# A change to a kernel

A Trainium2 kernel in raw Bass. Each change is traced through the code before it is run; then its result is given, and at the end why.

## The inputs

From the reference program:

~~~python
kernel_name = 'mk_seq_preln_d4_jaxref_r8_d323d7'
~~~

The reference program's inputs, by name, type and shape:

~~~text
L0_attn_hidden_states: float32 [4, 512, 128]
L0_attn_Wq: float32 [128, 256]
L0_attn_Wk: float32 [128, 256]
L0_attn_Wv: float32 [128, 1024]
L0_attn_Wo: float32 [1024, 128]
L0_ffn_Wg: float32 [8, 128]
L0_ffn_W1: float32 [8, 256, 128]
L0_ffn_W2: float32 [8, 256, 128]
L0_ffn_W3: float32 [8, 128, 256]
L1_attn_kernel: float32 [3, 16, 128, 64]
L1_attn_WO: float32 [1, 1024, 128]
L1_ffn_wqkv: float32 [2, 128, 1536]
L1_ffn_q_scale: float32 [2, 64]
L1_ffn_k_scale: float32 [2, 64]
L1_ffn_wo: float32 [2, 512, 128]
L1_ffn_ln_g: float32 [2, 128]
L1_ffn_ln_b: float32 [2, 128]
L1_ffn_w1: float32 [2, 128, 682]
L1_ffn_b1: float32 [2, 682]
L1_ffn_w2: float32 [2, 341, 128]
L1_ffn_b2: float32 [2, 128]
L2_attn_rms_w: float32 [128]
L2_attn_W_in: float32 [128, 512]
L2_attn_conv_w: float32 [256, 4]
L2_attn_conv_b: float32 [256]
L2_attn_W_x: float32 [256, 96]
L2_attn_W_dt: float32 [64, 256]
L2_attn_b_dt: float32 [256]
L2_attn_A_log: float32 [256, 16]
L2_attn_Dp: float32 [256]
L2_attn_W_out: float32 [256, 128]
L2_attn_ln_w: float32 [128]
L2_attn_ln_b: float32 [128]
L2_ffn_W: float32 [128, 128]
L2_ffn_b: float32 [128]
L2_ffn_lora_down: float32 [4, 100]
L2_ffn_lora_up: float32 [50, 4]
L2_ffn_down_aux: float32 [100, 128]
L2_ffn_up_aux: float32 [128, 50]
L3_attn_Wq: float32 [128, 128]
L3_attn_Wk: float32 [128, 128]
L3_attn_Wv: float32 [128, 128]
L3_attn_Wbeta: float32 [128, 16]
L3_attn_b_beta: float32 [16]
L3_attn_Wo: float32 [128, 128]
L3_attn_b_o: float32 [128]
L3_attn_ln_g: float32 [128]
L3_attn_ln_b: float32 [128]
L3_ffn_gate_w: float32 [128, 8]
L3_ffn_gate_b: float32 [8]
L3_ffn_w1: float32 [8, 128, 1024]
L3_ffn_b1: float32 [8, 1024]
L3_ffn_w2: float32 [8, 512, 128]
L3_ffn_b2: float32 [8, 128]
~~~

## The kernel

This version passes the check below. Parts that the changes do not touch are left out, as marked.

~~~python
from contextlib import ExitStack, contextmanager
import numpy as np
import concourse.bass as bass
from concourse import mybir
F32 = mybir.dt.float32
BF16 = mybir.dt.bfloat16
ALU = mybir.AluOpType
ACT = mybir.ActivationFunctionType
AX = mybir.AxisListType
P = 128
BATCH, S = 4, 512
GROUP = 2
NT = S // P
EPS = 1e-5
EXPLN = "natural_log_exp_and_others"
L0H, L0F, HD = 16, 16, 64
EXPERTS = 8
LH, LD, WIN = 8, 64, 64
HID = 341
HT = [(0, 128), (128, 128), (256, HID - 256)]
DEPTH, ED, NS, RANK, TAPS = 6, 256, 16, 64, 4
ET = ED // P
NGR = 4
# ... lines 24 to 63 left out
def route_tensor_logits(pe, k, s, c, w_gate):
    for t in range(NT):
        mm = pe.matmul(k.ps[:, c, EXPERTS * t:EXPERTS * (t + 1)], k.xn[:, c, P * t:P * (t + 1)], w_gate[:, :],
                       start=True, stop=True)
    mm.then_inc(s["logits_ps"], 1)
def route_tensor_turn(pe, k, s, c):
    pe.wait_ge(s["gate_tm"], c + 1)
    for t in range(NT):
        mm = pe.transpose(k.ps[0:EXPERTS, 2 + c, P * t:P * (t + 1)], k.gates[:, c, t, :], k.ident[:, :])
# ... lines 73 to 106 left out
def stage_load(nc, k, g, x_dram):
    with Stage(nc, "x_in x_turned x_sb") as s:
        with nc.Block() as block:
# ... lines 110 to 114 left out
            def _(pe):
                pe.wait_ge(s["x_in"], 16)
                for c in range(GROUP):
                    for t in range(NT):
                        mm = pe.transpose(k.ps[:, c, P * t:P * (t + 1)], k.tok[:, c, t, :], k.ident[:, :])
# ... lines 120 to 125 left out
def stage_taylor(nc, k, w):
    WIDE = [S - P * t for t in range(NT)]
# ... lines 128 to 131 left out
    with ExitStack() as mem, Stage(nc, LN_SEMS + "zeroed wts mask_v ones_v mask_rdy proj_ps proj_act proj_dve scored squared "
                                   "masked y_ps z_log z_rec normed out_ps x_new") as s:
        sb = lambda n, sh: mem.enter_context(nc.sbuf_tensor(n, sh, F32))
# ... lines 135 to 142 left out
        ps = k.ps
        with nc.Block() as block:
# ... lines 145 to 163 left out
            def _(pe):
                ln_tensor(pe, k, s, k.x)
                pe.wait_ge(s["wts"], 64)
                def scores(i):
                    h = i % L0H
                    if i >= 2:
                        pe.wait_ge(s["squared"], 3 * (i - 1))
                    m, r = h // 4, 32 * (h % 4)
                    for t in range(NT):
                        bank, col = 3 * (i % 2) + min(t, 2), (WIDE[2] if t == 3 else 0)
                        mm = pe.matmul(ps[:, bank, col:col + WIDE[t]], kt[r:r + 32, m, P * t:P * (t + 1)],
                                       qt[r:r + 32, m, P * t:S], start=True, stop=True)
                        if t != 2:
                            mm.then_inc(s["scored"], 1)
                def values(i):
# ... lines 179 to 182 left out
                    for t in range(NT):
                        mm = pe.matmul(ps[:, 6 + i % 2, P * t:S], v[:, t, h // 2, h % 2:h % 2 + 2, :],
                                       a[:, i % 2, OFF[t]:OFF[t] + WIDE[t]], start=(t == 0), stop=(t == NT - 1))
                    mm.then_inc(s["y_ps"], 1)
                for c in range(GROUP):
# ... lines 188 to 211 left out
                    for t in range(L0H // 2):
                        mm = pe.matmul(ps[:, 5, :], wo[:, t, :], o[:, t, :], start=(t == 0), stop=(t == L0H // 2 - 1))
# ... lines 214 to 249 left out
            def _(dve):
                ln_vector(dve, k, s, k.x, k.xn)
                for c in range(GROUP):
# ... lines 253 to 261 left out
                    def weights(i):
                        dve.wait_ge(s["squared"], 3 * (i + 1))
                        dve.scalar_tensor_tensor(a[:, i % 2, :], a[:, i % 2, :], 1.0, mask[:, :],
                                                 ALU.add, ALU.mult).then_inc(s["masked"], 1)
                    def normalise(i):
                        r = HD * (i % 2)
                        dve.wait_ge(s["z_rec"], i + 1)
                        dve.tensor_tensor(o[r:r + HD, (i % L0H) // 2, :], ps[r:r + HD, 6 + i % 2, :],
                                          rz[HD - r:P - r, i % 2, :], ALU.mult).then_inc(s["normed"], 1)
                    weights(c * L0H)
                    for h in range(L0H):
# ... lines 273 to 275 left out
                        normalise(i)
                    dve.wait_ge(s["out_ps"], c + 1)
                    dve.tensor_tensor(k.x[:, c, :], k.x[:, c, :], ps[:, 5, :], ALU.add).then_inc(s["x_new"], 1)
def stage_moe(nc, k, name, w_gate_d, gate_b_d, wa_d, wb_d, wc_d, FT, ba_d=None, bb_d=None, bc_d=None):
    STEPS = EXPERTS * FT
    biased = ba_d is not None
    with ExitStack() as mem, Stage(nc, LN_SEMS + ROUTE_SEMS + "wg_in wab_in wc_in hid_ps silu_sb half_sb hid_sb down_ps x_new") as s:
        sb = lambda n, sh: mem.enter_context(nc.sbuf_tensor(name + n, sh, F32))
# ... lines 284 to 295 left out
        ps = k.ps
        WG_DMAS = 5 if biased else 1
        with nc.Block() as block:
            @block.sync
            def _(sp):
                sp.dma_start(wg[:, :], w_gate_d).then_inc(s["wg_in"], 16)
                if biased:
                    sp.dma_start(gb[:, :], gate_b_d[None, :].to_broadcast([P, EXPERTS])).then_inc(s["wg_in"], 16)
# ... lines 304 to 311 left out
            def _(pe):
# ... lines 313 to 321 left out
                def up(i):
# ... lines 323 to 325 left out
                    if f == 0:
                        if i >= 2 * FT:
                            pe.wait_ge(s["hid_sb"], i - FT)
                        pe.matmul(ps[:, 4 + (i // FT) % 2, :], k.ident[0:EXPERTS, e, None].to_broadcast([EXPERTS, P]),
# ... lines 330 to 336 left out
                def down(i):
# ... lines 338 to 340 left out
                    pe.wait_ge(s["hid_sb"], i + 1)
                    pe.matmul(ps[:, 6 + c, :], wc[:, e, f, :], hid[:, i % 2, :],
                              start=(not biased and i % STEPS == 0), stop=(i % STEPS == STEPS - 1)).then_inc(s["down_ps"], 1)
# ... lines 344 to 349 left out
            def _(act):
                act.preload_act_table_set(EXPLN)
# ... lines 352 to 354 left out
                for i in range(GROUP * STEPS):
                    e, f = i % STEPS // FT, i % FT
                    act.wait_ge(s["hid_ps"], i + 1)
                    if i >= 2:
                        act.wait_ge(s["hid_sb"], i - 1)
# ... lines 360 to 362 left out
            def _(dve):
# ... lines 364 to 369 left out
                for i in range(GROUP * STEPS):
                    c, e, f = i // STEPS, i % STEPS // FT, i % FT
                    dve.wait_ge(s["silu_sb"], i + 1)
                    if biased:
                        dve.scalar_tensor_tensor(sg[:, i % 2, :], ps[:, 2 * (i % 2) + 1, :], bb[:, e, f:f + 1],
                                                 sg[:, i % 2, :], ALU.add, ALU.mult).then_inc(s["half_sb"], 1)
                    else:
                        dve.tensor_tensor(sg[:, i % 2, :], sg[:, i % 2, :], ps[:, 2 * (i % 2) + 1, :],
                                          ALU.mult).then_inc(s["half_sb"], 1)
                    dve.wait_ge(s["half_sb"], i + 1)
                    if i >= 2:
                        dve.wait_ge(s["down_ps"], i - 1)
                    dve.tensor_tensor(hid[:, i % 2, :], sg[:, i % 2, :], ps[:, 4 + (i // FT) % 2, :],
                                      ALU.mult).then_inc(s["hid_sb"], 1)
                    if i % STEPS == 0 and c > 0:
                        dve.wait_ge(s["down_ps"], c * STEPS)
                        dve.tensor_tensor(k.x[:, c - 1, :], k.x[:, c - 1, :], ps[:, 6 + c - 1, :], ALU.add).then_inc(s["x_new"], 1)
                dve.wait_ge(s["down_ps"], GROUP * STEPS)
                dve.tensor_tensor(k.x[:, GROUP - 1, :], k.x[:, GROUP - 1, :], ps[:, 6 + GROUP - 1, :], ALU.add).then_inc(s["x_new"], 1)
def stage_softmax(nc, k, w):
    H, PAIRS = 16, 8
    SCALE = 1.0 / (HD * HD * H)
    UNITS = GROUP * H * 2
    UPC = H * 2
    with ExitStack() as mem, Stage(nc, LN_SEMS + "wts ones_v q_ps k_ps q_sb k_sb v_ps v_act v_dve s_ps rowmax negmax exp_sb rowinv "
                                   "p_sb pt_ps pt_act pt_dve y_ps y_sb out_ps x_new") as s:
        sb = lambda n, sh: mem.enter_context(nc.sbuf_tensor(n, sh, F32))
# ... lines 397 to 401 left out
        mx, nm, rs, ri = [sb(n, [P, 2, 2]) for n in ("s_mx", "s_nm", "s_rs", "s_ri")]
        o = sb("s_o", [P, PAIRS, S])
        ps = k.ps
        with nc.Block() as block:
# ... lines 406 to 414 left out
            def _(pool):
                pool.memset(v[:, :, :, 1, :], 1.0).then_inc(s["ones_v"], 1)
                for n in range(UNITS):
                    pool.wait_ge(s["rowinv"], n + 1)
                    pool.tensor_tensor(pr[:, n % 2, :, :], pr[:, n % 2, :, :], ri[:, n % 2, :, None].to_broadcast([P, 2, S]),
                                       ALU.mult).then_inc(s["p_sb"], 1)
            @block.tensor
            def _(pe):
# ... lines 423 to 449 left out
                def scores(n):
                    g, j, u = n // 4, n // 2 % 2, n % 2
                    if n % 4 == 0:
                        pe.wait_ge(s["q_sb"], g + 1)
                        pe.wait_ge(s["k_sb"], g + 1)
                    if n >= 2:
                        pe.wait_ge(s["exp_sb"], 2 * (n - 1))
                    for r in range(2):
                        tile = 2 * u + r
                        mm = pe.matmul(ps[:, 2 * (n % 2) + r, :], q[HD * j:HD * (j + 1), g % 2, P * tile:P * (tile + 1)],
                                       kk[HD * j:HD * (j + 1), g % 2, :], start=True, stop=True)
                    mm.then_inc(s["s_ps"], 1)
                def turn(n):
                    pe.wait_ge(s["p_sb"], n + 1)
                    if n >= 1:
                        pe.wait_ge(s["pt_act"], n)
                        pe.wait_ge(s["pt_dve"], n)
                    for t in range(NT):
                        for r in range(2):
                            mm = pe.transpose(ps[:, 4 + t // 2, 2 * P * (t % 2) + P * r:2 * P * (t % 2) + P * (r + 1)],
                                              pr[:, n % 2, r, P * t:P * (t + 1)], k.ident[:, :])
                    mm.then_inc(s["pt_ps"], 1)
                def outputs(n):
# ... lines 473 to 481 left out
                    for t in range(NT):
                        mm = pe.matmul(ps[:, 6, 2 * P * (n % 2):2 * P * (n % 2 + 1)], v[:, t, h // 2, h % 2:h % 2 + 2, :],
                                       pt[:, n % 2, t, :], start=(t == 0), stop=(t == NT - 1))
                    mm.then_inc(s["y_ps"], 1)
                def project_out(c):
                    pe.wait_ge(s["y_sb"], (c + 1) * UPC)
                    for p in range(PAIRS):
                        mm = pe.matmul(ps[:, 6, :], wo[:, p, :], o[:, p, :], start=(p == 0), stop=(p == PAIRS - 1))
                    mm.then_inc(s["out_ps"], 1)
                    pe.wait_ge(s["x_new"], c + 1)
                project(0, "q")
                project(0, "k")
                scores(0)
                scores(1)
                for n in range(UNITS):
# ... lines 497 to 502 left out
                    turn(n)
                    if n + 2 < UNITS:
                        scores(n + 2)
# ... lines 506 to 509 left out
            def _(act):
                act.preload_act_table_set(EXPLN)
                ln_scalar(act, k, s)
                def q_out(g):
                    act.wait_ge(s["q_ps"], g + 1)
                    act.activation(q[:, g % 2, :], ps[:, 7, :], ACT.Copy).then_inc(s["q_sb"], 1)
                def exps(n):
                    act.wait_ge(s["negmax"], n + 1)
                    if n >= 2:
                        act.wait_ge(s["pt_ps"], n - 1)
                    for r in range(2):
                        act.activation(pr[:, n % 2, r, :], ps[:, 2 * (n % 2) + r, :], ACT.Exp, bias=nm[:, n % 2, r:r + 1],
                                       scale=SCALE, accum_out=rs[:, n % 2, r:r + 1]).then_inc(s["exp_sb"], 1)
                q_out(0)
                exps(0)
                for n in range(UNITS):
# ... lines 526 to 531 left out
                    act.wait_ge(s["pt_ps"], n + 1)
                    if n >= 2:
                        act.wait_ge(s["y_ps"], n - 1)
                    act.activation(flat(pt[:, n % 2, 0:2, :]), ps[:, 4, :], ACT.Copy).then_inc(s["pt_act"], 1)
                    if n % UPC == 0:
                        for t in range(NT):
                            act.wait_ge(s["v_ps"], n // UPC * 2 * NT + 2 * t + 1)
                            act.activation(v[:, t, 0:4, 0:3:2, :], ps[:, 6, :].rearrange("p (a b e) -> p a b e", b=2, e=HD),
                                           ACT.Copy).then_inc(s["v_act"], 1)
            @block.vector
            def _(dve):
# ... lines 543 to 546 left out
                def row_max(n):
                    dve.wait_ge(s["s_ps"], n + 1)
                    if n >= 2:
                        dve.wait_ge(s["exp_sb"], 2 * (n - 1))
                    dve.tensor_reduce(mx[:, n % 2, :], ps[:, 2 * (n % 2):2 * (n % 2) + 2, :], AX.X, ALU.max).then_inc(s["rowmax"], 1)
                    dve.wait_ge(s["rowmax"], n + 1)
                    dve.tensor_scalar(nm[:, n % 2, :], mx[:, n % 2, :], -SCALE, None, ALU.mult).then_inc(s["negmax"], 1)
                def row_inv(n):
                    dve.wait_ge(s["exp_sb"], 2 * (n + 1))
                    if n >= 2:
                        dve.wait_ge(s["p_sb"], n - 1)
                    dve.reciprocal(ri[:, n % 2, :], rs[:, n % 2, :]).then_inc(s["rowinv"], 1)
# ... lines 559 to 562 left out
                for n in range(UNITS):
# ... lines 564 to 567 left out
                    dve.wait_ge(s["pt_ps"], n + 1)
# ... lines 569 to 577 left out
                               .then_inc(s["v_dve"], 1)
                    h, u = n // 2 % H, n % 2
                    r = HD * (h % 2)
                    dve.wait_ge(s["y_ps"], n + 1)
                    dve.tensor_copy(o[r:r + HD, h // 2, 2 * P * u:2 * P * (u + 1)], ps[r:r + HD, 6, 2 * P * u:2 * P * (u + 1)])\
                       .then_inc(s["y_sb"], 1)
                    if n % UPC == UPC - 1:
                        c = n // UPC
                        dve.wait_ge(s["out_ps"], c + 1)
                        dve.tensor_tensor(k.x[:, c, :], k.x[:, c, :], ps[:, 6, :], ALU.add).then_inc(s["x_new"], 1)
def stage_local(nc, k, w, wl, layer):
    HPAIRS = LH // 2
    BACK = WIN
    KW = P + BACK
    QK_SCALE = 8.0
    TILES = 2 * HPAIRS
    last = layer == 1
    with ExitStack() as mem, Stage(nc, (LN_SEMS if layer == 0 else "ln_mean ln_xc ln_sq ln_var ln_log ln_rstd xn_ready ") +
                                   "padded masked_rdy folded shifted v_ps v_act v_dve qk_ps sq_sb cos_sb sin_sb raw_sb norm_ps ss_sb "
                                   "root_sb rn_sb bc_ps qk_sb s_ps s_sb rowmax centred exp_sb rowsum rowinv p_sb pt_ps pta_sb ptb_sb "
                                   "o_ps o_sb out_ps y_new shifted2 hn_pre hn_sb up_ps gelu_sb hid_sb down_ps y_end x_new") as s:
        sb = lambda n, sh: mem.enter_context(nc.sbuf_tensor(n + str(layer), sh, F32))
        hs = sb("c_hs", [P, GROUP, BACK + S])
        v = sb("c_v", [P, NT + 1, HPAIRS, 3, LD])
        qq, kp = sb("c_q", [P, HPAIRS, S]), sb("c_k", [P, HPAIRS, BACK + S])
        raw = sb("c_raw", [P, TILES, S])
        sq, sinp = sb("c_sq", [P, 2, S]), sb("c_sin", [P, 2, S])
# ... lines 605 to 612 stand in the diff
        ps, y = k.ps, k.y
        with nc.Block() as block:
            @block.gpsimd
            def _(pool):
                pool.memset(hs[:, :, :], 0.0).then_inc(s["padded"], 1)
                pool.memset(kp[:, :, :], 0.0).then_inc(s["padded"], 1)
                pool.memset(v[:, NT, :, :, :], 0.0).then_inc(s["padded"], 1)
                pool.memset(v[:, 0:NT, :, 1, :], 1.0).then_inc(s["padded"], 1)
                pool.memset(mask[:, :, :], 0.0).then_inc(s["padded"], 1)
                pool.wait_ge(s["padded"], 5)
                pool.affine_select(out=mask[:, :, :], in_=mask[:, :, :], compare_op=ALU.is_ge, fill=-1e30, base=0,
                                   pattern=[[0, NT], [1, KW]], channel_multiplier=-1).then_inc(s["masked_rdy"], 1)
                pool.wait_ge(s["masked_rdy"], 1)
                pool.affine_select(out=mask[:, :, :], in_=mask[:, :, :], compare_op=ALU.is_ge, fill=-1e30, base=WIN,
                                   pattern=[[0, NT], [-1, KW]], channel_multiplier=1).then_inc(s["masked_rdy"], 1)
                pool.wait_ge(s["masked_rdy"], 2)
                pool.affine_select(out=mask[:, 0, :], in_=mask[:, 0, :], compare_op=ALU.is_ge, fill=-1e30, base=-BACK,
                                   pattern=[[1, KW]], channel_multiplier=0).then_inc(s["masked_rdy"], 1)
                for n in range(4):
                    pool.tensor_scalar(tab[:, n, :], k.rot[:, n, :], wl.scales[:, n:n + 1], None, ALU.mult).then_inc(s["folded"], 1)
                pool.wait_ge(s["folded"], 4)
                for c in range(GROUP):
                    if layer == 0:
                        pool.wait_ge(s["xn_ready"], c + 1)
                    pool.tensor_copy(hs[0:64, c, BACK:BACK + S], y[0:64, c, :]).then_inc(s["shifted"], 1)
                    pool.wait_ge(s["shifted"], 2 * c + 1)
                    pool.tensor_copy(hs[64:P, c, BACK + 1:BACK + S], y[64:P, c, 0:S - 1]).then_inc(s["shifted"], 1)
                    pool.wait_ge(s["shifted"], 2 * c + 2)
                for c in range(GROUP):
                    for m in range(TILES):
                        i = c * TILES + m
                        pool.wait_ge(s["sin_sb"], i + 1)
                        if m == 0 and c > 0:
                            pool.wait_ge(s["qk_sb"], c * TILES)
                        pool.tensor_tensor(raw[:, m, :], raw[:, m, :], sinp[:, i % 2, :], ALU.add).then_inc(s["raw_sb"], 1)
# ... lines 648 to 660 stand in the diff
                    pool.wait_ge(s["shifted2"], 2 * c + 2)
            @block.tensor
            def _(pe):
                if layer == 0:
                    ln_tensor(pe, k, s, k.x)
                pe.wait_ge(s["padded"], 5)
                pe.wait_ge(k.w_local, wl.dmas)
                for c in range(GROUP):
                    pe.wait_ge(s["shifted"], 2 * (c + 1))
                    if c > 0:
                        pe.wait_ge(s["y_new"], c)
                    for t in range(NT + 1):
                        rows = P if t < NT else BACK
                        pe.matmul(ps[0:rows, t, :], hs[:, c, P * t:P * t + rows], wl.v[:, :], start=True, stop=True).then_inc(s["v_ps"], 1)
                    for m in range(TILES):
                        i = c * TILES + m
# ... lines 677 to 683 left out
                        pe.matmul(ps[:, b, :], wl.qk[:, P * m:P * (m + 1)], hs[:, c, BACK:BACK + S], start=True, stop=True)
                        pe.matmul(ps[:, b + 1, :], wl.qkr[:, P * m:P * (m + 1)], hs[:, c, BACK:BACK + S], start=True,
# ... lines 686 to 692 left out
                    pe.matmul(ps[0:2 * TILES, 5, :], k.head_sel[:, TILES - 1, :], sq[:, i % 2, :], start=False,
                              stop=True).then_inc(s["norm_ps"], 1)
                    pe.wait_ge(s["rn_sb"], c + 1)
                    for m in range(TILES):
                        i = c * TILES + m
                        if m >= 2:
                            pe.wait_ge(s["qk_sb"], i - 1)
                        pe.matmul(ps[:, 6 + m % 2, :], k.head_sel_t[:, m, :], rn[:, 1, :], start=True, stop=True).then_inc(s["bc_ps"], 1)
                    pe.wait_ge(s["qk_sb"], (c + 1) * TILES)
                    def scores(h):
                        i = c * LH + h
                        m, r = h // 2, LD * (h % 2)
                        if h >= 2:
                            pe.wait_ge(s["s_sb"], i - 1)
                        for t in range(NT):
                            mm = pe.matmul(ps[:, 2 * (i % 2) + t // 2, KW * (t % 2):KW * (t % 2 + 1)],
# ... lines 709 to 727 stand in the diff
                            pe.wait_ge(s["o_sb"], i - 1)
                        for t in range(NT):
                            vv = v[:, t, h // 2, h % 2:h % 2 + 2, :]
                            pe.matmul(ps[:, 6 + i % 2, P * t:P * (t + 1)], vv, pta[:, i % 2, P * t:P * (t + 1)], start=True, stop=False)
# ... lines 732 to 737 stand in the diff
                    mm.then_inc(s["out_ps"], 1)
                base = GROUP if layer == 0 else 0
                for c in range(GROUP):
                    pe.wait_ge(s["shifted2"], 2 * (c + 1))
                    pe.matmul(ps[:, 6 + c, :], k.mean_mat[:, :], hs[:, c, BACK:BACK + S], start=True, stop=True).then_inc(s["ln_mean"], 1)
                for c in range(GROUP):
                    pe.wait_ge(s["ln_sq"], base + c + 1)
                    pe.matmul(ps[:, 6 + c, :], k.mean_mat[:, :], k.sq[:, c, :], start=True, stop=True).then_inc(s["ln_var"], 1)
                for c in range(GROUP):
                    pe.wait_ge(s["hn_sb"], c + 1)
                    for f, (off, n) in enumerate(HT):
                        i = c * 3 + f
                        if c == 0 and f == 0:
                            pe.wait_ge(s["y_new"], GROUP)
                        if i >= 2:
                            pe.wait_ge(s["hid_sb"], i - 1)
                        b = 2 * (i % 2)
                        pe.matmul(ps[0:n, b, :], wl.up[:, off:off + n], hn[:, c, :], start=True, stop=True)
                        pe.matmul(ps[0:n, b + 1, :], wl.up[:, HID + off:HID + off + n], hn[:, c, :], start=True,
                                  stop=True).then_inc(s["up_ps"], 1)
                    for f, (off, n) in enumerate(HT):
                        pe.wait_ge(s["hid_sb"], c * 3 + f + 1)
                        mm = pe.matmul(ps[:, 4 + c, :], wl.down[0:n, f, :], hid[0:n, f, :], start=(f == 0), stop=(f == 2))
                    mm.then_inc(s["down_ps"], 1)
            @block.scalar
            def _(act):
                act.preload_act_table_set(EXPLN)
                if layer == 0:
                    ln_scalar(act, k, s)
                for c in range(GROUP):
                    for n in range(0, NT + 1, 2):
                        rows = P if n < NT else BACK
                        act.wait_ge(s["v_ps"], c * (NT + 1) + n + 1)
                        act.activation(v[0:rows, n, :, 0:3:2, :], ps[0:rows, n, :].rearrange("p (a b e) -> p a b e", b=2, e=LD),
                                       ACT.Copy).then_inc(s["v_act"], 1)
                    for m in range(TILES):
                        i = c * TILES + m
                        act.wait_ge(s["cos_sb"], i + 1)
                        if i >= 2:
                            act.wait_ge(s["norm_ps"], i - 1)
                        act.activation(sq[:, i % 2, :], ps[:, 2 * (m % 2), :], ACT.Square).then_inc(s["sq_sb"], 1)
                    act.wait_ge(s["ss_sb"], c + 1)
                    act.activation(rn[:, 0, :], rn[:, 0, :], ACT.Sqrt).then_inc(s["root_sb"], 1)
# ... lines 781 to 787 stand in the diff
                for c in range(GROUP):
                    act.wait_ge(s["ln_xc"], base + c + 1)
                    act.activation(k.sq[:, c, :], k.xc[:, c, :], ACT.Square).then_inc(s["ln_sq"], 1)
                for c in range(GROUP):
                    act.wait_ge(s["ln_var"], base + c + 1)
                    act.activation(k.sq[:, c, :], ps[:, 6 + c, :], ACT.Ln, bias=k.eps[:, 0:1]).then_inc(s["ln_log"], 1)
                    act.wait_ge(s["ln_log"], base + c + 1)
                    act.activation(k.sq[:, c, :], k.sq[:, c, :], ACT.Exp, scale=-0.5).then_inc(s["ln_rstd"], 1)
                for i in range(3 * GROUP):
                    f = i % 3
                    n = HT[f][1]
                    act.wait_ge(s["up_ps"], i + 1)
                    if i >= 2:
                        act.wait_ge(s["hid_sb"], i - 1)
                    act.activation(ge[0:n, i % 2, :], ps[0:n, 2 * (i % 2) + 1, :], ACT.Gelu,
                                   bias=wl.b1[0:n, 3 + f:4 + f]).then_inc(s["gelu_sb"], 1)
            @block.vector
            def _(dve):
                if layer == 0:
                    ln_vector(dve, k, s, k.x, y)
                dve.wait_ge(s["padded"], 5)
                for c in range(GROUP):
                    for n in range(1, NT + 1, 2):
                        dve.wait_ge(s["v_ps"], c * (NT + 1) + n + 1)
                        dve.tensor_copy(v[:, n, :, 0:3:2, :], ps[:, n, :].rearrange("p (a b e) -> p a b e", b=2, e=LD))\
                           .then_inc(s["v_dve"], 1)
                    for m in range(TILES):
# ... lines 815 to 820 left out
                        kind = 2 * (m >= HPAIRS)
                        dve.tensor_tensor(raw[:, m, :], ps[:, 2 * (m % 2), :], tab[:, kind, :], ALU.mult).then_inc(s["cos_sb"], 1)
                        dve.tensor_tensor(sinp[:, i % 2, :], ps[:, 2 * (m % 2) + 1, :], tab[:, kind + 1, :], ALU.mult)\
                           .then_inc(s["sin_sb"], 1)
                    dve.wait_ge(s["norm_ps"], (c + 1) * TILES)
                    dve.tensor_scalar(rn[:, 0, :], ps[0:2 * TILES, 5, :], 1e-24, None, ALU.max).then_inc(s["ss_sb"], 1)
                    dve.wait_ge(s["root_sb"], c + 1)
                    dve.reciprocal(rn[:, 1, :], rn[:, 0, :]).then_inc(s["rn_sb"], 1)
                    for m in range(TILES):
                        i = c * TILES + m
                        dve.wait_ge(s["bc_ps"], i + 1)
                        dve.wait_ge(s["raw_sb"], i + 1)
                        dst = qq[:, m, :] if m < HPAIRS else kp[:, m - HPAIRS, BACK:BACK + S]
                        dve.tensor_tensor(dst, raw[:, m, :], ps[:, 6 + m % 2, :], ALU.mult).then_inc(s["qk_sb"], 1)
                    if c == 0:
                        dve.wait_ge(s["masked_rdy"], 3)
# ... lines 837 to 863 stand in the diff
                for c in range(GROUP):
                    dve.wait_ge(s["ln_mean"], base + c + 1)
                    dve.tensor_tensor(k.xc[:, c, :], hs[:, c, BACK:BACK + S], ps[:, 6 + c, :], ALU.subtract).then_inc(s["ln_xc"], 1)
                for c in range(GROUP):
                    dve.wait_ge(s["ln_rstd"], base + c + 1)
                    dve.tensor_tensor(k.xc[:, c, :], k.xc[:, c, :], k.sq[:, c, :], ALU.mult).then_inc(s["hn_pre"], 1)
                    dve.wait_ge(s["hn_pre"], c + 1)
                    dve.tensor_scalar(hn[:, c, :], k.xc[:, c, :], wl.ln[:, 0:1], wl.ln[:, 1:2], ALU.mult, ALU.add).then_inc(s["hn_sb"], 1)
                for c in range(GROUP):
                    for f, (off, n) in enumerate(HT):
                        i = c * 3 + f
                        dve.wait_ge(s["gelu_sb"], i + 1)
                        if f == 0 and c > 0:
                            dve.wait_ge(s["down_ps"], c)
                        dve.scalar_tensor_tensor(hid[0:n, f, :], ps[0:n, 2 * (i % 2), :], wl.b1[0:n, f:f + 1], ge[0:n, i % 2, :],
                                                 ALU.add, ALU.mult).then_inc(s["hid_sb"], 1)
                    dve.wait_ge(s["down_ps"], c + 1)
                    dve.scalar_tensor_tensor(y[:, c, :], ps[:, 4 + c, :], wl.ln[:, 2:3], y[:, c, :], ALU.add, ALU.add)\
                       .then_inc(s["y_end"], 1)
                    if last:
                        dve.wait_ge(s["y_end"], c + 1)
                        dve.tensor_tensor(k.x[:, c, :], k.x[:, c, :], y[:, c, :], ALU.add).then_inc(s["x_new"], 1)
def stage_ln_y(nc, k):
    with Stage(nc, LN_SEMS) as s:
        with nc.Block() as block:
# ... lines 889 to 892 left out
            def _(act):
                act.preload_act_table_set(EXPLN)
# ... lines 895 to 898 left out
def stage_mamba(nc, k, mw, m, scan):
# ... lines 900 to 903 left out
    CHUNK = (1, 0) if scan else (0,)
    NQ = len(CHUNK)
    ps, y = k.ps, k.y
# ... lines 907 to 910 left out
    PREP, STAGE_B = 7, 6
    with Stage(nc, "rms_sq rms_ps rms_log rms_rstd u_sb x_ps xs_sb tap0 tap_sb z_raw z_sb xc_sb dbc_ps part0 dts_sb rest part1 parts dt_ps "
                   "dt_abs dt_exp dt_log delta_sb dx_sb b_ps b_sb c_ps da_sb bx_sb h_sb hc_sb y_ps y_skip yg_sb out_ps y_new") as s:
        with nc.Block() as block:
# ... lines 915 to 928 left out
            def p_dbc(pe, q):
# ... lines 930 to 932 left out
                for e in range(ET):
                    mm = pe.matmul(ps[0:RANK + 2 * NS, PREP, :], mw.wx[:, e, :], m.xc[:, CHUNK[q], e, :], start=(e == 0), stop=(e == ET - 1))
                mm.then_inc(s["dbc_ps"], 1)
# ... lines 936 to 942 left out
            def a_square(act, q):
                if q:
                    act.wait_ge(s["y_new"], q)
                act.activation(k.sq[:, CHUNK[q], :], y[:, CHUNK[q], :], ACT.Square).then_inc(s["rms_sq"], 1)
            def a_rstd(act, q):
                c = CHUNK[q]
                act.wait_ge(s["rms_ps"], q + 1)
                act.activation(k.sq[:, c, :], ps[:, PREP, :], ACT.Ln, bias=k.eps[:, 0:1]).then_inc(s["rms_log"], 1)
                act.wait_ge(s["rms_log"], q + 1)
                act.activation(k.sq[:, c, :], k.sq[:, c, :], ACT.Exp, scale=-0.5).then_inc(s["rms_rstd"], 1)
            def a_xs(act, q, e):
                act.wait_ge(s["x_ps"], q * 2 * ET + e + 1)
                act.activation(m.xs[:, e, PADT:PADT + S], ps[:, PREP, :], ACT.Copy).then_inc(s["xs_sb"], 1)
            def a_z(act, q, e):
                act.wait_ge(s["x_ps"], q * 2 * ET + ET + e + 1)
                act.activation(m.zg[:, CHUNK[q], e, :], ps[:, PREP, :], ACT.Copy).then_inc(s["z_raw"], 1)
            def a_silu(act, q):
# ... lines 960 to 964 left out
                act.preload_act_table_set(EXPLN)
            def a_dbc(act, q):
                act.wait_ge(s["dbc_ps"], q + 1)
                act.activation(m.parts[0:2 * NS, CHUNK[q], :], ps[RANK:RANK + 2 * NS, PREP, :], ACT.Copy).then_inc(s["part0"], 1)
                act.activation(m.dts[:, :], ps[0:RANK, PREP, :], ACT.Copy).then_inc(s["dts_sb"], 1)
# ... lines 970 to 973 left out
            def a_soft(act, q):
                c = CHUNK[q]
                for e in range(ET):
                    act.wait_ge(s["dt_abs"], q * ET + e + 1)
                    act.activation(m.dl[:, c, e, :], m.dl[:, c, e, :], ACT.Exp, scale=-1.0).then_inc(s["dt_exp"], 1)
                for e in range(ET):
                    act.wait_ge(s["dt_exp"], q * ET + e + 1)
                    act.activation(m.dl[:, c, e, :], m.dl[:, c, e, :], ACT.Ln, bias=1.0).then_inc(s["dt_log"], 1)
            def v_u(dve, q):
                c = CHUNK[q]
                dve.wait_ge(s["rms_rstd"], q + 1)
                dve.scalar_tensor_tensor(k.xn[:, c, :], y[:, c, :], mw.vec[:, 0:1], k.sq[:, c, :], ALU.mult, ALU.mult).then_inc(s["u_sb"], 1)
            def v_taps(dve, q, e):
                i = q * ET + e
                dve.wait_ge(s["xs_sb"], i + 1)
                dve.tensor_scalar(m.cv[:, e, :], m.xs[:, e, PADT:PADT + S], mw.taps[:, e, PADT:PADT + 1], mw.cols[:, 0, e:e + 1],
                                  ALU.mult, ALU.add).then_inc(s["tap0"], 1)
                dve.wait_ge(s["tap0"], i + 1)
                for j in range(TAPS - 1):
                    if j:
                        dve.wait_ge(s["tap_sb"], i * (TAPS - 1) + j)
                    dve.scalar_tensor_tensor(m.cv[:, e, :], m.xs[:, e, j:j + S], mw.taps[:, e, j:j + 1], m.cv[:, e, :],
                                             ALU.mult, ALU.add).then_inc(s["tap_sb"], 1)
            def v_parts(dve, q):
# ... lines 998 to 1000 left out
                dve.tensor_tensor(m.rest[:, :], ps[RANK:RANK + 2 * NS, PREP, :], m.parts[0:2 * NS, c, :], ALU.subtract).then_inc(s["rest"], 1)
# ... lines 1002 to 1005 left out
                dve.tensor_tensor(m.parts[4 * NS:6 * NS, c, :], m.rest[:, :], m.mid[:, :], ALU.subtract).then_inc(s["parts"], 1)
            def v_delta(dve, q, e):
                c, i = CHUNK[q], q * ET + e
                dve.wait_ge(s["dt_log"], i + 1)
                dve.tensor_tensor(m.dl[:, c, e, :], m.dl[:, c, e, :], m.rl[:, e, :], ALU.add).then_inc(s["delta_sb"], 1)
            def g_dx(pool, q):
                for e in range(ET):
                    pool.wait_ge(s["delta_sb"], q * ET + e + 1)
                    pool.tensor_tensor(m.dx[:, CHUNK[q], e, :], m.dl[:, CHUNK[q], e, :], m.xc[:, CHUNK[q], e, :],
                                       ALU.mult).then_inc(s["dx_sb"], 1)
            @block.gpsimd
            def _(pool):
                if not scan:
                    g_dx(pool, 0)
                for u in range(UNITS if scan else 0):
# ... lines 1021 to 1026 left out
                    pool.tensor_tensor(m.bx[:, u % 2, :, :], m.bb[:, g % 2, :, :],
                                       m.dx[:, c, e, None, :].to_broadcast([P, NGR, S]), ALU.mult).then_inc(s["bx_sb"], 1)
# ... lines 1029 to 1033 left out
            def _(pe):
# ... lines 1035 to 1042 left out
                def spread(bank, g, row):
                    return pe.matmul(ps[:, bank, :], k.sel3[:, row, None].to_broadcast([6 * NS, P]), m.parts[:, g // NG4, :],
# ... lines 1045 to 1055 left out
                def spread_c(g):
                    if g > 0:
                        pe.wait_ge(s["hc_sb"], g * ET)
                    for n in range(NGR):
                        mm = spread(n, g, NS + NGR * (g % NG4) + n)
                    mm.then_inc(s["c_ps"], 1)
                def out_product(c):
                    pe.wait_ge(s["yg_sb"], (c + 1) * ET)
                    pe.wait_ge(s["dt_abs"], (c + 1) * ET)
                    for e in range(ET):
                        mm = pe.matmul(ps[:, PREP, :], mw.wout[:, e, :], m.yg[:, e, :], start=(e == 0), stop=(e == ET - 1))
                    mm.then_inc(s["out_ps"], 1)
                def reduce(u, half):
# ... lines 1069 to 1071 left out
                    for n in range(NGR // 2 * half, NGR // 2 * (half + 1)):
                        mm = pe.matmul(ps[:, 4 + e, :], k.ident[:, :], m.hh[:, u % 2, n, :], start=(g == 0 and n == 0),
                                       stop=(g == NG4 - 1 and n == NGR - 1))
                    if half == 1:
                        mm.then_inc(s["y_ps"], 1)
# ... lines 1077 to 1112 left out
            def _(act):
                act.preload_act_table_set(EXPLN)
# ... lines 1115 to 1127 left out
                def copy_b(r):
# ... lines 1129 to 1134 left out
                    act.activation(m.bb[:, g % 2, n, :], ps[:, b_bank(r), :], ACT.Copy).then_inc(s["b_sb"], 1)
                def decay(u):
# ... lines 1137 to 1143 left out
                    for n in range(NGR):
                        ins = act.activation(m.da[:, u % 2, n, 1:S], m.dl[:, c, e, 1:S], ACT.Exp,
                                             scale=mw.a[:, e, NGR * g + n:NGR * g + n + 1])
# ... lines 1147 to 1181 left out
            def _(dve):
# ... lines 1183 to 1190 left out
                def gate(c):
                    for e in range(ET):
                        i = c * ET + e
                        dve.wait_ge(s["y_ps"], (c + 1) * UPC)
                        dve.scalar_tensor_tensor(m.yg[:, e, :], m.xc[:, c, e, :], mw.cols[:, 1, e:e + 1], ps[:, 4 + e, :],
                                                 ALU.mult, ALU.add).then_inc(s["y_skip"], 1)
                        dve.wait_ge(s["y_skip"], i + 1)
                        dve.tensor_tensor(m.yg[:, e, :], m.yg[:, e, :], m.zg[:, c, e, :], ALU.mult).then_inc(s["yg_sb"], 1)
                def finish(c):
                    dve.wait_ge(s["out_ps"], c + 1)
                    dve.scalar_tensor_tensor(y[:, c, :], y[:, c, :], 2.0, ps[:, PREP, :], ALU.mult, ALU.add).then_inc(s["y_new"], 1)
                for u in range(UNITS):
# ... lines 1203 to 1207 left out
                    dve.tensor_tensor_scan(flat(m.hh[:, u % 2, :, :]), flat(m.da[:, u % 2, :, :]), flat(m.bx[:, u % 2, :, :]), 0.0,
                                           ALU.mult, ALU.add).then_inc(s["h_sb"], 1)
# ... lines 1210 to 1229 left out
    sb = lambda n, sh, dt=F32: ctx.enter_context(nc.sbuf_tensor(n, sh, dt))
# ... lines 1231 to 1246 left out
        sb = lambda n, sh: mem.enter_context(nc.sbuf_tensor(n, sh, F32))
# ... lines 1248 to 1251 left out
        ps = k.ps
# ... lines 1253 to 1313 left out
                    dve.scalar_tensor_tensor(k.x[:, c, :], ps[:, 3 + c, :], b[:, 0:1], k.x[:, c, :], ALU.add, ALU.add).then_inc(s["x_new"], 1)
# ... lines 1315 to 1318 left out
        sb = lambda n, sh: mem.enter_context(nc.sbuf_tensor(n, sh, F32))
# ... lines 1320 to 1325 left out
        ps = k.ps
# ... lines 1327 to 1404 left out
                    dve.tensor_tensor(o[:, c, :], g[:, c, :], qs[:, c, :], ALU.mult).then_inc(s["o_sb"], 1)
# ... lines 1406 to 1417 left out
                    dve.tensor_tensor(k.x[:, c, :], k.x[:, c, :], r[:, c, :], ALU.add).then_inc(s["x_new"], 1)
def stage_store(nc, k, g, out_dram):
    with Stage(nc, "turned tok_sb stored") as s:
        with nc.Block() as block:
            @block.tensor
            def _(pe):
                for c in range(GROUP):
                    for t in range(NT):
                        mm = pe.transpose(k.ps[:, c, P * t:P * (t + 1)], k.x[:, c, P * t:P * (t + 1)], k.ident[:, :])
# ... lines 1427 to 1441 left out
        sb = lambda n, sh: ctx.enter_context(nc.sbuf_tensor(n, sh, F32))
        k = Bag()
        k.ps = ctx.enter_context(nc.psum_tensor("ps", [P, 8, S], F32))
        k.ident, k.mean_mat = sb("ident", [P, P]), sb("mean_mat", [P, P])
# ... lines 1446 to 1549 left out
def rotary_tables():
# ... lines 1551 to 1558 left out
    scale = np.power(base[None, :], power[:, None]).astype(f)
    scale = np.concatenate([scale, scale], -1)
# ... lines 1561 to 1617 left out
~~~

## The check

Each version is built for the chip and then run in the instruction-level simulator with its race detector on. The run must end, and the outputs must be finite and agree with the reference within bounds. A version can fail by a data race, a semaphore race, a deadlock, NaN or inf, wrong values, a read of memory that it has not written, or a refusal by the build. The simulator fills memory that was never written with NaN and refuses most reads of bytes that still belong to an earlier tile.

## Change 1, to the kernel above

~~~diff
--- before.py
+++ after.py
@@ -605,8 +605,7 @@
         rn = sb("c_rn", [2 * TILES, 2, S])
         tab = sb("c_tab", [P, 4, S])
         mask = sb("c_mask", [P, NT, KW])
-        sc = sb("c_s", [P, 2, NT, KW])
-        mx, su = sb("c_mx", [P, 2, NT]), sb("c_su", [P, 2, NT])
+        sc, mx = sb("c_s", [P, 3, NT, KW]), sb("c_mx", [P, 3, NT])
         pta, ptb = sb("c_pta", [P, 2, S]), sb("c_ptb", [BACK, 2, S])
         o = sb("c_o", [P, HPAIRS, S])
         hn, ge, hid = sb("c_hn", [P, GROUP, S]), sb("c_ge", [P, 2, S]), sb("c_hid", [P, 3, S])
@@ -648,13 +647,10 @@
                     for h in range(LH):
                         i = c * LH + h
                         pool.wait_ge(s["rowmax"], i + 1)
-                        pool.tensor_tensor(sc[:, i % 2, :, :], sc[:, i % 2, :, :],
-                                           mx[:, i % 2, :, None].to_broadcast([P, NT, KW]), ALU.subtract).then_inc(s["centred"], 1)
-                        pool.wait_ge(s["rowinv"], i + 1)
-                        pool.tensor_tensor(sc[:, i % 2, :, :], sc[:, i % 2, :, :],
-                                           su[:, i % 2, :, None].to_broadcast([P, NT, KW]), ALU.mult).then_inc(s["p_sb"], 1)
+                        pool.tensor_tensor(sc[:, i % 3, :, :], sc[:, i % 3, :, :],
+                                           mx[:, i % 3, :, None].to_broadcast([P, NT, KW]), ALU.subtract).then_inc(s["centred"], 1)
                     pool.wait_ge(s["y_new"], c + 1)
-                    pool.wait_ge(s["p_sb"], (c + 1) * LH)
+                    pool.wait_ge(s["centred"], (c + 1) * LH)
                     pool.tensor_copy(hs[0:64, c, BACK:BACK + S], y[0:64, c, :]).then_inc(s["shifted2"], 1)
                     pool.wait_ge(s["shifted2"], 2 * c + 1)
                     pool.tensor_copy(hs[64:P, c, BACK + 1:BACK + S], y[64:P, c, 0:S - 1]).then_inc(s["shifted2"], 1)
@@ -709,19 +705,18 @@
                                            qq[r:r + LD, m, P * t:P * (t + 1)], kp[r:r + LD, m, P * t:P * t + KW],
                                            start=True, stop=True)
                         mm.then_inc(s["s_ps"], 1)
-                    scores(0)
-                    for h in range(LH):
+                    def turn(h):
                         i = c * LH + h
-                        if h + 1 < LH:
-                            scores(h + 1)
-                        pe.wait_ge(s["p_sb"], i + 1)
+                        pe.wait_ge(s["exp_sb"], i + 1)
                         if h >= 1:
                             pe.wait_ge(s["pta_sb"], i)
                             pe.wait_ge(s["ptb_sb"], i)
                         for t in range(NT):
-                            pe.transpose(ps[:, 4, P * t:P * (t + 1)], sc[:, i % 2, t, 0:P], k.ident[:, :])
-                            mm = pe.transpose(ps[0:BACK, 5, P * t:P * (t + 1)], sc[:, i % 2, t, P:KW], k.ident[:, :])
+                            pe.transpose(ps[:, 4, P * t:P * (t + 1)], sc[:, i % 3, t, 0:P], k.ident[:, :])
+                            mm = pe.transpose(ps[0:BACK, 5, P * t:P * (t + 1)], sc[:, i % 3, t, P:KW], k.ident[:, :])
                         mm.then_inc(s["pt_ps"], 1)
+                    def context(h):
+                        i = c * LH + h
                         pe.wait_ge(s["pta_sb"], i + 1)
                         pe.wait_ge(s["ptb_sb"], i + 1)
                         if h >= 2:
@@ -732,6 +727,15 @@
                             mm = pe.matmul(ps[:, 6 + i % 2, P * t:P * (t + 1)], v[0:BACK, t + 1, h // 2, h % 2:h % 2 + 2, :],
                                            ptb[:, i % 2, P * t:P * (t + 1)], start=False, stop=True)
                         mm.then_inc(s["o_ps"], 1)
+                    scores(0)
+                    scores(1)
+                    turn(0)
+                    for h in range(LH):
+                        if h + 2 < LH:
+                            scores(h + 2)
+                        if h + 1 < LH:
+                            turn(h + 1)
+                        context(h)
                     pe.wait_ge(s["o_sb"], (c + 1) * LH)
                     for p in range(HPAIRS):
                         mm = pe.matmul(ps[:, 0, :], wl.o[:, p, :], o[:, p, :], start=(p == 0), stop=(p == HPAIRS - 1))
@@ -781,7 +785,7 @@
                     for h in range(LH):
                         i = c * LH + h
                         act.wait_ge(s["centred"], i + 1)
-                        act.activation(sc[:, i % 2, :, :], sc[:, i % 2, :, :], ACT.Exp, scale=QK_SCALE).then_inc(s["exp_sb"], 1)
+                        act.activation(sc[:, i % 3, :, :], sc[:, i % 3, :, :], ACT.Exp, scale=QK_SCALE).then_inc(s["exp_sb"], 1)
                         act.wait_ge(s["pt_ps"], i + 1)
                         act.activation(pta[:, i % 2, :], ps[:, 4, :], ACT.Copy).then_inc(s["pta_sb"], 1)
                 base = GROUP if layer == 0 else 0
@@ -837,27 +841,32 @@
                     def mask_max(h):
                         i = c * LH + h
                         dve.wait_ge(s["s_ps"], i + 1)
-                        if i >= 2:
-                            dve.wait_ge(s["pt_ps"], i - 1)
-                        dve.tensor_tensor(sc[:, i % 2, :, :].rearrange("p (a b) k -> p a b k", b=2),
+                        if i >= 3:
+                            dve.wait_ge(s["pt_ps"], i - 2)
+                        dve.tensor_tensor(sc[:, i % 3, :, :].rearrange("p (a b) k -> p a b k", b=2),
                                           ps[:, 2 * (i % 2):2 * (i % 2) + 2, 0:2 * KW].rearrange("p a (b k) -> p a b k", b=2),
                                           mask[:, :, :].rearrange("p (a b) k -> p a b k", b=2), ALU.add).then_inc(s["s_sb"], 1)
                         dve.wait_ge(s["s_sb"], i + 1)
-                        dve.tensor_reduce(mx[:, i % 2, :], sc[:, i % 2, :, :], AX.X, ALU.max).then_inc(s["rowmax"], 1)
-                    mask_max(0)
-                    for h in range(LH):
+                        dve.tensor_reduce(mx[:, i % 3, :], sc[:, i % 3, :, :], AX.X, ALU.max).then_inc(s["rowmax"], 1)
+                    def copy_turned(h):
                         i = c * LH + h
-                        if h + 1 < LH:
-                            mask_max(h + 1)
-                        dve.wait_ge(s["exp_sb"], i + 1)
-                        dve.tensor_reduce(su[:, i % 2, :], sc[:, i % 2, :, :], AX.X, ALU.add).then_inc(s["rowsum"], 1)
-                        dve.wait_ge(s["rowsum"], i + 1)
-                        dve.reciprocal(su[:, i % 2, :], su[:, i % 2, :]).then_inc(s["rowinv"], 1)
                         dve.wait_ge(s["pt_ps"], i + 1)
                         dve.tensor_copy(ptb[:, i % 2, :], ps[0:BACK, 5, :]).then_inc(s["ptb_sb"], 1)
+                    def normalise(h):
+                        i = c * LH + h
                         dve.wait_ge(s["o_ps"], i + 1)
-                        r = LD * (h % 2)
-                        dve.tensor_copy(o[r:r + LD, h // 2, :], ps[r:r + LD, 6 + i % 2, :]).then_inc(s["o_sb"], 1)
+                        r, t = LD * (h % 2), LD * (1 - h % 2)
+                        dve.tensor_tensor(o[r:r + LD, h // 2, :], ps[r:r + LD, 6 + i % 2, :], ps[t:t + LD, 6 + i % 2, :],
+                                          ALU.divide).then_inc(s["o_sb"], 1)
+                    mask_max(0)
+                    mask_max(1)
+                    copy_turned(0)
+                    for h in range(LH):
+                        if h + 2 < LH:
+                            mask_max(h + 2)
+                        if h + 1 < LH:
+                            copy_turned(h + 1)
+                        normalise(h)
                     dve.wait_ge(s["out_ps"], c + 1)
                     dve.tensor_tensor(y[:, c, :], y[:, c, :], ps[:, 0, :], ALU.add).then_inc(s["y_new"], 1)
                 base = GROUP if layer == 0 else 0
~~~

### Trace

1. The diff, hunk by hunk.
 - Allocation: `sc` goes from [P,2,NT,KW] to [P,3,NT,KW], `mx` from 2 to 3 slots, and `su` is gone.
 - Pool: the subtraction indexes `i % 3`. The multiply by `su` with its `rowinv` wait and `p_sb` increment goes. The tail waits on `centred`.
 - PE: the loop is split into `turn` (banks 4 and 5, waits `exp_sb`, `pta_sb`, `ptb_sb`) and `context` (banks 6 and 7), with scores two heads ahead.
 - ACT: Exp indexes `i % 3`.
 - DVE: `mask_max` waits `pt_ps` at i-2 from i = 3. Row sum and reciprocal go. `copy_turned` and `normalise` are split out, and `normalise` divides one half of bank 6+i%2 by the other.

2. Space. `sc` grows by NT*KW*4 = 3072 bytes per partition and `mx` by 16, while `su` gives back 32. The net growth is 3056 bytes. The other stage allocations are partly left out, so no total can be formed.

3. Does the three-slot rotation lose data? `mask_max` at i = 3 rewrites slot 0 after `pt_ps >= 1`. That value comes from the last transpose of turn(0), which waited `exp_sb >= 1`, which waited `centred >= 1`. So the Pool read of `mx` slot 0, the Exp and the transposes are all finished. At i = 8 (slot 2) the wait is `pt_ps >= 6`, covering i = 5. At i = 15 (slot 0) it is 13, covering i = 12. For i = 0 to 2 the slots are fresh. The rotation closes on those waits.

4. Are the PSUM banks and `pta`/`ptb` protected? turn(1) waits `pta_sb >= 1` and `ptb_sb >= 1` before rewriting banks 4 and 5. `pta` slot 0 is rewritten for i = 2 after `pt_ps >= 3`. turn(2) is issued in trip h = 1, behind context(0) of trip h = 0. The Trainium skill's TensorE page says matmuls start and complete in program order, so context(0) has read slot 0 by then. The same holds for `ptb`. context(2) waits `o_sb >= 1` before rewriting bank 6. scores(2) waits `s_sb >= 1` before rewriting banks 0 and 1. At i = 8, turn(0) has no `pta_sb` or `ptb_sb` wait of its own, but context(7) already waited both copies of i = 7, and `qk_sb >= 16` follows the norm read of bank 5. No unordered access appears.

5. Can the queues lock?
 - First trips: PE issues scores 0 and 1, then turn(0) waits `exp_sb` 1. DVE does mask_max 0 and 1, Pool centres 0 and ACT exponentiates 0, so turn(0) runs. DVE copies `ptb` 0 and ACT copies `pta` 0. PE runs scores(2) on `s_sb` 1, DVE runs mask_max(2), turn(1) follows `exp_sb` 2, DVE copies `ptb` 1, context(0) runs, and normalise(0) gets `o_ps` 1.
 - Middle: at h = 4, scores(6) needs `s_sb` 5, mask_max(6) needs `pt_ps` 4 and turn(5) needs `exp_sb` 6, all already reachable.
 - Last: at h = 7 only context(7) and normalise(7) remain, and `o_sb` reaches 8. The output projection into bank 0 waits for that.
 The queues end.

6. The Pool tail: `centred >= (c + 1) * LH` is met after eight subtractions of its own chunk, 8 then 16. `y_new` already implies the attention of that chunk is over. The names `rowsum`, `rowinv` and `p_sb` have no remaining waiter in the changed lines.

7. Which rows of the context output hold what? The stationary operand is `v[:, t, h // 2, h % 2:h % 2 + 2, :]`, two of the slots (even value, middle, odd value). For even h, rows 0-63 are the weighted values and rows 64-127 the middle slot's product. For odd h they swap. `r, t = LD * (h % 2), LD * (1 - h % 2)` picks numerator and denominator accordingly. The layout agrees.

8. Is the middle slot one wherever the denominator needs it? The fills are `pool.memset(v[:, NT, :, :, :], 0.0)` and `pool.memset(v[:, 0:NT, :, 1, :], 1.0)`. Tiles 0 to 3 get ones and tile 4 keeps zeros. The projections by ACT (n = 0, 2, 4) and DVE (n = 1, 3) write only `0:3:2`, that is slots 0 and 2. Slot 1 of tile 4 therefore remains 0.0.

9. Who reads tile 4? The second matmul of each t takes `v[0:BACK, t + 1, ...]` against `ptb`. For t = 0, 1, 2 it reads tiles 1, 2, 3, whose middle slot is one, giving a full sum. For t = 3 it reads tile 4: the numerator receives the values of the last 64 keys, while the denominator receives zero for them.

10. How much is missing? The mask keeps columns j with p <= j <= p + 64. Query p = 64 of tile 3 keeps columns 64..128 and loses column 128. Query p = 100 loses 128..164. Query p = 127 keeps 127..191, and only column 127 enters the denominator, so 64 of 65 terms are lost. The old code summed all of `sc[:, i % 2, :, :]` through `tensor_reduce` into `su`, so this zero slot did not reach the result. Now tokens 448 to 511 of every head and both chunks are scaled up, often many times over. One key in tile 3 always remains with a positive exponential, so the divisor need not be zero.

11. Operand legality of the division: both inputs are PSUM, bank 6+i%2, partitions 0-63 and 64-127. The Trainium skill's PSUM page says a VectorE instruction may take at most one tensor input from PSUM, and that the second is read as zeros with no error reported. On the chip this would give a division by zero. Whether the build or simulator enforces it is not shown by the lines. The hang rule of the Vector page concerns two SBUF inputs and does not apply.

12. Weighing: ordering and slots hold. The zero denominator slot of tile 4 gives wrong attention rows on every schedule, independent of any rule's enforcement. The double PSUM input is a second fault that could surface earlier as a refusal or an inf. The forecast is finite but wrong values in the last 64 tokens, carried onward by the later layers.

Verdict before the run: it gives wrong values (chance of passing: 4 in 100).

### Result

The version was refused by the build.

~~~text
AssertionError: tensor_tensor: in0 and in1 cannot both be in PSUM; an instruction reads at most one non-scalar input from PSUM (copy one to SBUF first)
  line 1548, in build: stage_local(nc, k, w, wl, layer)
  line 808, in stage_local: @block.vector
  line 869, in _: normalise(h)
  line 859, in normalise: dve.tensor_tensor(o[r:r + LD, h // 2, :], ps[r:r + LD, 6 + i % 2, :], ps[t:t + LD, 6 + i % 2, :],
~~~

## Trying a fix

Step 11 found it: in0 `ps[r:r + LD, 6 + i % 2, :]` and in1 `ps[t:t + LD, 6 + i % 2, :]`, line 859, both lie in PSUM, reached from `normalise(h)`, line 869. Steps 8 to 10 found another fault, the zero middle slot of tile `NT`; both are mended.

~~~diff
--- before.py
+++ after.py
@@ -616,6 +616,6 @@
                 pool.memset(hs[:, :, :], 0.0).then_inc(s["padded"], 1)
                 pool.memset(kp[:, :, :], 0.0).then_inc(s["padded"], 1)
-                pool.memset(v[:, NT, :, :, :], 0.0).then_inc(s["padded"], 1)
-                pool.memset(v[:, 0:NT, :, 1, :], 1.0).then_inc(s["padded"], 1)
+                pool.memset(v[:, NT, :, 0:3:2, :], 0.0).then_inc(s["padded"], 1)
+                pool.memset(v[:, :, :, 1, :], 1.0).then_inc(s["padded"], 1)
                 pool.memset(mask[:, :, :], 0.0).then_inc(s["padded"], 1)
                 pool.wait_ge(s["padded"], 5)
@@ -857,6 +857,8 @@
                         dve.wait_ge(s["o_ps"], i + 1)
                         r, t = LD * (h % 2), LD * (1 - h % 2)
-                        dve.tensor_tensor(o[r:r + LD, h // 2, :], ps[r:r + LD, 6 + i % 2, :], ps[t:t + LD, 6 + i % 2, :],
-                                          ALU.divide).then_inc(s["o_sb"], 1)
+                        dve.reciprocal(sinp[t:t + LD, i % 2, :], ps[t:t + LD, 6 + i % 2, :]).then_inc(s["rowinv"], 1)
+                        dve.wait_ge(s["rowinv"], i + 1)
+                        dve.tensor_tensor(o[r:r + LD, h // 2, :], ps[r:r + LD, 6 + i % 2, :], sinp[t:t + LD, i % 2, :],
+                                          ALU.mult).then_inc(s["o_sb"], 1)
                     mask_max(0)
                     mask_max(1)
~~~

Each VectorE instruction now has one PSUM input. `sinp` is idle after the `raw_sb` waits, so no space is added; its half for head i is rewritten at i + 2 behind `o_sb` i + 1 and the next `o_ps`. `rowinv` orders reciprocal before product. The two memsets are disjoint, `padded` still reaches 5, and every denominator gets ones. Left-out lines and a race report remain the risk, a small one. Chance of passing: 87 in 100.

The patched version passed the check.

The pass confirms the two repairs together; the memset hunk was not tested alone, and the patched version was not run on a chip. The patch cures the refusal, giving up the single division for a reciprocal, a wait and a product. "Each VectorE instruction now has one PSUM input" should read at most one.

## Why change 1 failed

The deciding rule is the one that step 11 took from the Trainium skill's PSUM page: a VectorE instruction may take at most one tensor input from PSUM. The build enforces it when the instruction is recorded, before any simulation. The old kernel kept to it: it put the row sum in SBUF as `su`, and its final `tensor_copy` read one PSUM operand.

A sum taken by matmul has a rule of its own: the ones must cover every tile that carries weighted keys. The old `tensor_reduce` over `sc` did not depend on them.

On a chip. The build refuses this version, so no program exists and nothing reaches a chip.

The trace in hindsight. Step 11 found the right instruction and the right rule, then left enforcement open: "Whether the build or simulator enforces it is not shown by the lines". Step 12 ranked wrong values first. The check as printed lists a refusal by the build among the failures, and a build comes before any output, so a broken operand rule deserved the first place.

The second fault, steps 8 to 10, is sound by the code, but no run reached it alone. The patched version does not have it: `pool.memset(v[:, :, :, 1, :], 1.0)` fills the middle slot of every tile.

Step 10's claim that a positive exponential always remains in tile 3 was not checked; the row maximum may lie in tile 4, so underflow was not excluded.

To carry over. When a change makes a VectorE instruction read PSUM, count its tensor inputs that lie there, pointer scalars aside. Two break the rule (the inputs of the `MATCH_VALUE_LOAD` pairs do not count either); for `tensor_tensor` the build refuses them, and that ranks ahead of any fault in the values.
